# A change to a kernel

A Trainium2 kernel in raw Bass. Each change is traced through the code before it is run; then its result is given, and at the end why.

## The inputs

From the reference program:

~~~python
kernel_name = 'mk_decoder_postln_d4_seqx_r4_60b82e'
~~~

The reference program's inputs, by name, type and shape:

~~~text
x: float32 [8, 100, 256]
ctx_1024: float32 [8, 361, 256]
mask_SxS_bc0: bool [100, 100]
mask_Bx1xSxS2_ik0: int32 [8, 1, 100, 361]
L0_attn_Wq: float32 [256, 256]
L0_attn_Wk: float32 [256, 256]
L0_attn_Wv: float32 [256, 256]
L0_attn_Wo: float32 [256, 256]
L0_xattn_Wq: float32 [256, 256]
L0_xattn_bq: float32 [256]
L0_xattn_Wk: float32 [256, 256]
L0_xattn_bk: float32 [256]
L0_xattn_Wv: float32 [256, 256]
L0_xattn_bv: float32 [256]
L0_xattn_Wp: float32 [256, 256]
L0_xattn_bp: float32 [256]
L0_ffn_weight: float32 [256, 256]
L0_ffn_ln_gamma: float32 [256]
L0_ffn_ln_beta: float32 [256]
L1_attn_w_in: float32 [1024, 256]
L1_attn_w_conv: float32 [512, 1, 4]
L1_attn_w_xproj: float32 [96, 512]
L1_attn_w_dt: float32 [512, 64]
L1_attn_b_dt: float32 [512]
L1_attn_A_log: float32 [512, 16]
L1_attn_D: float32 [512]
L1_attn_w_out: float32 [256, 512]
L1_xattn_Wq: float32 [256, 1024]
L1_xattn_bq: float32 [1024]
L1_xattn_Wk: float32 [256, 1024]
L1_xattn_bk: float32 [1024]
L1_xattn_Wv: float32 [256, 1024]
L1_xattn_bv: float32 [1024]
L1_xattn_Wo: float32 [1024, 256]
L1_xattn_bo: float32 [256]
L1_ffn_wq: float32 [256, 256]
L1_ffn_wk: float32 [256, 256]
L1_ffn_wv: float32 [256, 256]
L1_ffn_wp: float32 [256, 256]
L1_ffn_wo: float32 [256, 256]
L1_ffn_ln1_g: float32 [256]
L1_ffn_ln1_b: float32 [256]
L1_ffn_ln2_g: float32 [256]
L1_ffn_ln2_b: float32 [256]
L1_ffn_sel_w: float32 [256, 32]
L1_ffn_keys: float32 [32, 256, 128]
L1_ffn_values: float32 [32, 128, 256]
L2_attn_norm_w: float32 [256]
L2_attn_Wq: float32 [256, 256]
L2_attn_Wk: float32 [256, 256]
L2_attn_Wv: float32 [256, 256]
L2_attn_Wbeta: float32 [8, 256]
L2_attn_bbeta: float32 [8]
L2_attn_Wig: float32 [8, 256]
L2_attn_big: float32 [8]
L2_attn_Wog: float32 [8, 256]
L2_attn_bog: float32 [8]
L2_attn_Wout: float32 [256, 256]
L2_attn_bout: float32 [256]
L2_xattn_Wq: float32 [256, 256]
L2_xattn_Wk: float32 [256, 256]
L2_xattn_Wv: float32 [256, 256]
L2_xattn_hist_W: float32 [256, 512]
L2_xattn_hist_b: float32 [512]
L2_xattn_hist_ln_g: float32 [512]
L2_xattn_hist_ln_b: float32 [512]
L2_xattn_ctx_W1: float32 [512, 128]
L2_xattn_ctx_b1: float32 [128]
L2_xattn_ctx_W2: float32 [128, 1]
L2_xattn_ctx_b2: float32 [1]
L2_xattn_kg_W1: float32 [512, 256]
L2_xattn_kg_b1: float32 [256]
L2_xattn_kg_ln_g: float32 [256]
L2_xattn_kg_ln_b: float32 [256]
L2_xattn_kg_W2: float32 [256, 144]
L2_xattn_kg_b2: float32 [144]
L2_xattn_proj_W: float32 [256, 256]
L2_xattn_proj_b: float32 [256]
L2_ffn_gate_w: float32 [15, 256]
L2_ffn_fc1_w: float32 [15, 512, 256]
L2_ffn_fc1_b: float32 [15, 512]
L2_ffn_geglu_mult: float32 [15, 256]
L2_ffn_fc2_w: float32 [15, 256, 256]
L2_ffn_fc2_b: float32 [15, 256]
L2_ffn_s_fc1_w: float32 [1024, 256]
L2_ffn_s_fc1_b: float32 [1024]
L2_ffn_s_geglu_mult: float32 [512]
L2_ffn_s_fc2_w: float32 [256, 512]
L2_ffn_s_fc2_b: float32 [256]
L3_attn_wqk: float32 [256, 256]
L3_attn_wov: float32 [256, 256]
L3_xattn_W_q: float32 [256, 256]
L3_xattn_W_k: float32 [256, 256]
L3_xattn_W_v: float32 [256, 256]
L3_xattn_W_o: float32 [256, 256]
L3_ffn_g_shared: float32 [256]
L3_ffn_W1_s: float32 [2, 256, 1024]
L3_ffn_b1_s: float32 [2, 1024]
L3_ffn_W2_s: float32 [2, 1024, 256]
L3_ffn_b2_s: float32 [2, 256]
L3_ffn_g_routed: float32 [256]
L3_ffn_W1_r: float32 [8, 256, 1024]
L3_ffn_b1_r: float32 [8, 1024]
L3_ffn_W2_r: float32 [8, 1024, 256]
L3_ffn_b2_r: float32 [8, 256]
L3_ffn_centroids: float32 [256, 8]
~~~

## The kernel

This version passes the check below. Parts that the changes do not touch are left out, as marked.

~~~python
from collections import namedtuple
from contextlib import ExitStack, contextmanager
import numpy as np
import concourse.bass as bass
import concourse.mybir as mybir
F32 = mybir.dt.float32
F32R = mybir.dt.float32r
I32 = mybir.dt.int32
U8 = mybir.dt.uint8
ALU = mybir.AluOpType
ACT = mybir.ActivationFunctionType
AX = mybir.AxisListType
B, S, D = 8, 100, 256
KEYS = 361
P = 128
# ... lines 16 to 71 left out
def norm_sum_vector(dve, st, s, y, x_b, bias, j=0):
# ... lines 73 to 80 left out
def norm_stats_vector(dve, st, s, j=0):
# ... lines 82 to 84 left out
def normalise_vector(dve, st, s, j=0, gain=None, shift=None):
# ... lines 86 to 96 left out
def rstd_pool(pool, st, s, j=0, eps=1e-5):
# ... lines 98 to 101 left out
def store_pool(pool, st, s, x_b, j=0):
    pool.wait_ge(s.xnew_ready, j + 1)
    pool.tensor_copy(x_b, st.xnew[:, j, :]).then_inc(s.x_stored, 1)
def turn_tensor(pe, st, s, bank, j=0):
    pe.wait_ge(s.xnew_ready, j + 1)
    for k in range(KT):
        last = pe.transpose(st.ps[:, bank, k * S:(k + 1) * S], st.xnew[:, j, k * P:(k + 1) * P], st.ident[0:S, 0:S])
    last.then_inc(s.xnew_turned, 1)
def store_scalar(act, st, s, bank, xt_b, j=0):
# ... lines 111 to 113 left out
    def sb(n, shape):
        return ctx.enter_context(nc.sbuf_tensor(f"{name}_{n}", shape, F32))
    wide = State()
    wide.ps, wide.ident, wide.minus_half, wide.xnew = st.ps, st.ident, st.minus_half, st.X
# ... lines 118 to 128 left out
def attention(nc, st, name, heads, hd, cross, w, bias=None, plus_one=False, mask=None, mask_dram=None,
# ... lines 130 to 144 left out
    bias = bias or {}
    masked = mask is not None or mask_dram is not None or bd is not None or conv is not None
    xT = st.XT if xT is None else xT
    head_mask = st.head_mask[hd] if hpt > 1 else None
# ... lines 149 to 171 left out
        for i, (kind, part) in enumerate(parts):
# ... lines 173 to 176 left out
    with ExitStack() as ctx:
        def sb(n, shape, dt=F32):
            return ctx.enter_context(nc.sbuf_tensor(f"{name}_{n}", shape, dt))
# ... lines 180 to 184 left out
        kT = sb("kT", [P, 2, nf, nk]) if not own else None
# ... lines 186 to 212 left out
        sems = ["xcur_ready", "ctx_ready", "kern_ready", "side_ready", "side_copied0", "side_copied1", "q_rotated", "k_rotated", "rope_step",
# ... lines 214 to 216 left out
        with turns_of(nc, B // per_turn) as turn, stage_sems(nc, sems + NORM_SEMS, looped=B > per_turn) as s, nc.Block(no_gpsimd_drain=True) as block:
# ... lines 218 to 233 left out
            def score_tile(n):
# ... lines 235 to 437 left out
            def _(act):
                def copy_out(x):
                    kind, j, part = x
                    bank = side_bank(x)
                    act.wait_ge(s.side_ready, place[x] + 1)
                    tiles = lambda n: st.ps[:, bank, 0:n * S].rearrange("p (m t) -> p m t", m=n)
                    if kind in ("q", "rq"):
                        if j >= 2 and hpt > 1:
                            act.wait_ge(s.q_spread, (j - 1) * nf)
                        step = act.activation((q_sb if kind == "q" else rq_sb)[:, j % 2, part:part + qper, :], tiles(qper), ACT.Copy, scale=scale)
                    elif kind in ("k", "rk"):
                        to = (kT if kind == "k" else rk_sb)[:, j % 2, part, :]
                        if rope and j >= 2:
                            act.wait_ge(s.k_rotated, j - 1)
                        if "k" in bias:
                            step = act.activation(to, st.ps[:, bank, 0:nk], ACT.Identity, bias=bias["k"][:, part:part + 1])
                        else:
                            step = act.activation(to, st.ps[:, bank, 0:nk], ACT.Copy)
                    elif kind == "v":
                        t, col = part
                        rows = min(krows, nk - t * krows)
                        step = act.activation(vals[0:rows, j % nv, t, col:col + vw], st.ps[0:rows, bank, 0:vw], ACT.Copy)
                    elif kind == "turn_o":
                        n = min(4, nf - part)
                        step = act.activation(oT[:, j % 2, part:part + n, :], tiles(n), ACT.Copy)
                    elif kind == "turn_x":
                        step = act.activation(inner.turned[:, :, batch(j), :] if inner else st.XT[:, :, batch(j), :], tiles(KT), ACT.Copy)
                    step.then_inc(side_copied[place[x] % 2], 1)
# ... lines 466 to 496 left out
            def _(dve):
                def copy_out(x):
                    kind, j, part = x
                    bank = side_bank(x)
                    dve.wait_ge(s.side_ready, place[x] + 1)
                    copied = side_copied[place[x] % 2]
                    if kind == "q":
                        if j >= 2 and hpt > 1:
                            dve.wait_ge(s.q_spread, (j - 1) * nf)
                        dve.scalar_tensor_tensor(q_sb[:, j % 2, part:part + qper, :], st.ps[:, bank, 0:qper * S].rearrange("p (m t) -> p m t", m=qper),
                                                 scale, bias["q"][:, part:part + qper].unsqueeze(2).to_broadcast([P, qper, S]),
                                                 ALU.mult, ALU.add).then_inc(copied, 1)
                    elif kind == "v":
                        t, col = part
                        rows = min(krows, nk - t * krows)
                        dve.tensor_tensor(vals[0:rows, j % nv, t, col:col + vw], st.ps[0:rows, bank, 0:vw], bias["v"][0:rows, col:col + vw],
                                          ALU.add).then_inc(copied, 1)
                    else:
                        resid = norm.resid[:, j, :]
                        if "o" in bias:
                            dve.wait_ge(s.bias_added, j + 1)
                        dve.tensor_tensor(resid, st.ps[0:S, bank, 0:D], resid if "o" in bias else x_b(j), ALU.add).then_inc(copied, 1)
                        dve.wait_ge(copied, place[x] // 2 + 1)
                        norm_stats_vector(dve, norm, s, j)
# ... lines 521 to 601 left out
SLOT = 32
def quad_attention(nc, st, name, w, bias=None, plus_one=False, rope=None, mask_dram=None):
    H, HD = 16, 16
# ... lines 605 to 607 left out
    S_BANK, T_BANK, O_BANK, SIDE = 0, 4, 6, 7
    HALF = B // 2
    with ExitStack() as ctx:
        def sb(n, shape, dt=F32):
            return ctx.enter_context(nc.sbuf_tensor(f"{name}_{n}", shape, dt))
        norm = all_batches(nc, ctx, st, f"{name}_heads")
        q_pad = sb("q_pad", [P, 2, KT, B, S])
        kT = sb("kT", [P, 2, KT, KEYS])
# ... lines 616 to 628 left out
        sems = ["vals_set", "probs_set", "shift_set", "x_biased",
# ... lines 630 to 633 left out
        with stage_sems(nc, sems + NORM_SEMS) as s, nc.Block(no_gpsimd_drain=True) as block:
# ... lines 635 to 637 left out
            pair_tile = lambda a: st.ps[0:S, S_BANK + 2 * a:S_BANK + 2 * a + 2, 0:KEYS]
# ... lines 639 to 732 left out
            def _(pe):
# ... lines 734 to 774 left out
                def scores(h):
# ... lines 776 to 791 left out
                    for r in (2 * a, 2 * a + 1):
                        group = slice(SLOT * r, SLOT * (r + 1))
                        last = pe.matmul(score_bank(r), q_pad[group, par, m, j, :], kT[group, j % 2, m, :], start=True, stop=True,
                                         tile_position=(SLOT * r, 0))
# ... lines 796 to 848 left out
            def _(act):
                def copy_out(x):
                    kind, j, part = x
                    if kind == "k":
                        act.wait_ge(s.k_ready, KT * j + part + 1)
                        ps = st.ps[:, front_bank(kind, j, part), 0:KEYS]
                        if bias:
                            step = act.activation(kT[:, j % 2, part, :], ps, ACT.Identity, bias=bias["k"][:, part:part + 1])
                        else:
                            step = act.activation(kT[:, j % 2, part, :], ps, ACT.Copy)
                        step.then_inc(s.k_copied, 1)
                    elif kind == "rk":
                        act.wait_ge(s.rk_ready, KT * j + part + 1)
                        if j > 0:
                            act.wait_ge(s.rope_step, 3 * (KT * (j - 1) + part + 1))
                        act.activation(rk_sb[:, part, :], st.ps[:, front_bank(kind, j, part), 0:KEYS], ACT.Copy).then_inc(s.rk_copied, 1)
                    elif kind == "inv":
                        act.wait_ge(s.inv_spread, j + 1)
                        act.activation(r_sb[:, j % 2, :], side[:, 0:KT * S], ACT.Copy).then_inc(s.inv_copied, 1)
                    elif kind == "turn_x":
                        act.wait_ge(s.xnew_turned, j + 1)
                        act.activation(st.XT[:, :, j, :], side[:, 0:KT * S].rearrange("p (k t) -> p k t", k=KT), ACT.Copy).then_inc(s.x_stored, 1)
                def exponentials(h):
                    n, a = divmod(h, 2)
                    act.wait_ge(s.max_ready if mask_dram is None else s.masked_ready, h + 1)
                    if h == 0:
                        act.wait_ge(s.probs_set, 1)
# ... lines 876 to 905 left out
            def _(dve):
                def copy_out(x):
                    kind, j, part = x
                    if kind in ("q", "rq") and rope:
# ... lines 910 to 913 left out
                        if kind == "q":
                            dve.wait_ge(s.q_ready, i + 1)
                            dve.tensor_tensor(by_batch(q_turned[:, part, :]), ps, wide(rope.cos), ALU.mult).then_inc(s.q_cos, 1)
                        else:
# ... lines 918 to 921 left out
                            dve.tensor_tensor(by_batch(q_turned[:, part, :]), by_batch(q_turned[:, part, :]), out, ALU.add).then_inc(s.q_sum, 1)
                            dve.wait_ge(s.q_sum, i + 1)
                            for par in range(2):
                                dve.tensor_scalar(q_pad[:, par, part, j * HALF:(j + 1) * HALF, :], by_batch(q_turned[:, part, :]),
                                                  st.quarter16[:, par:par + 1], -1.0, ALU.mult, ALU.mult).then_inc(s.q_copied, 1)
                    elif kind == "q":
                        dve.wait_ge(s.q_ready, KT * j + part + 1)
                        ps = st.ps[:, front_bank(kind, j, part), 0:HALF * S].rearrange("p (b t) -> p b t", t=S)
                        for par in range(2):
# ... lines 931 to 935 left out
                            step.then_inc(s.q_copied, 1)
                    elif kind == "v":
                        dve.wait_ge(s.v_ready, T * j + part + 1)
# ... lines 939 to 947 left out
                        step.then_inc(s.v_copied, 1)
                    elif kind == "y":
                        dve.wait_ge(s.y_ready, j + 1)
                        if bias:
                            dve.wait_ge(s.x_biased, j + 1)
# ... lines 953 to 955 left out
                def maxima(h):
                    n, a = divmod(h, 2)
                    dve.wait_ge(s.scores_ready, h + 1)
# ... lines 959 to 975 left out
                    dve.tensor_reduce(nmax[:, n % 2, 2 * a:2 * a + 2], pair_tile(a), AX.X, ALU.max, negate=True).then_inc(s.max_ready, 1)
# ... lines 977 to 1020 left out
def self_heads(nc, st, name, w, bias=None, mask=None, conv=None, xT=None, inner=None, between=None):
    H, HD = 16, 16
# ... lines 1023 to 1028 left out
    with ExitStack() as ctx:
        def sb(n, shape, dt=F32):
            return ctx.enter_context(nc.sbuf_tensor(f"{name}_{n}", shape, dt))
        norm = all_batches(nc, ctx, st, f"{name}_heads")
        q_pad = sb("q_pad", [P, 2, KT, B, S])
        kT = sb("kT", [P, KT, B, S])
# ... lines 1035 to 1048 left out
        sems = ["vals_set", "kept_set", "x_biased", "q_ready", "q_even_copied", "q_odd_copied", "k_ready", "k_copied", "v_ready", "v_copied",
# ... lines 1050 to 1053 left out
        with stage_sems(nc, sems + NORM_SEMS) as s, nc.Block(no_gpsimd_drain=True) as block:
# ... lines 1055 to 1073 left out
            def wait_side(pe, x):
# ... lines 1075 to 1079 left out
                if kind == "k":
                    pe.wait_ge(s.k_copied, KT * j + part + 1)
                elif kind == "v":
                    pe.wait_ge(s.v_copied, j + 1)
# ... lines 1084 to 1125 left out
            def _(pool):
# ... lines 1127 to 1129 left out
                if bias is not None:
                    for j in range(B):
                        pool.tensor_tensor(norm.resid[:, j, :], x_b(j), bias, ALU.add).then_inc(s.x_biased, 1)
                for j in range(B):
# ... lines 1134 to 1136 left out
                    pool.tensor_copy(rinv_wide[:, j % 2, :].rearrange("q (h d) -> q h d", d=HD),
                                     rinv[:, j, :].unsqueeze(2).to_broadcast([S, H, HD])).then_inc(s.inv_widened, 1)
# ... lines 1139 to 1144 left out
            def _(pe):
                def project(kind, j, part):
                    bank = front_bank(kind, j, part)
                    if kind in ("q", "k"):
# ... lines 1149 to 1151 left out
                        last.then_inc(s.q_ready if kind == "q" else s.k_ready, 1)
                    else:
                        for k in range(KT):
                            last = pe.matmul(st.ps[0:S, bank, 0:D], xT[:, k, j, :], w.v[:, k, :], start=(k == 0), stop=(k == KT - 1))
                        last.then_inc(s.v_ready, 1)
# ... lines 1157 to 1175 left out
                def positions(part):
# ... lines 1177 to 1188 left out
                    for par in range(2):
                        for i in range(2):
                            r = 2 * (q % 2) + i
                            group = slice(SLOT * r, SLOT * (r + 1))
# ... lines 1193 to 1195 left out
                def scores(j):
# ... lines 1197 to 1199 left out
                    if j == 0:
                        pe.wait_ge(s.v_copied, 1)
                    if j % HALF == 0:
                        pe.wait_ge(s.k_copied, KT * (j // HALF + 1))
# ... lines 1204 to 1207 left out
                    for n in range(G):
                        m, par = divmod(n, 2)
                        for r in range(G):
                            group = slice(SLOT * r, SLOT * (r + 1))
                            last = pe.matmul(score_bank(r)[:, n, :], q_pad[group, par, m, j, :], kT[group, m, j, :], start=True, stop=True,
                                             tile_position=(SLOT * r, 0))
                    last.then_inc(s.scores_ready, 1)
# ... lines 1215 to 1235 left out
                def values(j):
                    pe.wait_ge(s.even_copied, 2 * j + 2)
                    pe.wait_ge(s.odd_copied, 2 * j + 2)
                    pe.wait_ge(s.v_copied, j + 1)
# ... lines 1240 to 1252 left out
                if between:
                    pe.wait_ge(s.k_copied, KT)
# ... lines 1255 to 1305 left out
            def _(act):
                def copy_q(j):
                    act.wait_ge(s.q_ready, KT * j + 2)
# ... lines 1309 to 1311 left out
                def copy_out(kind, j, part=0):
                    if kind == "k":
                        act.wait_ge(s.k_ready, KT * j + part + 1)
                        act.activation(kT[:, part, j * HALF:(j + 1) * HALF, :].rearrange("p b t -> p (b t)"),
                                       st.ps[:, front_bank("k", j, part), 0:HALF * S], ACT.Copy).then_inc(s.k_copied, 1)
                    elif kind == "inv":
                        act.wait_ge(s.inv_spread, j + 1)
                        act.activation(r_sb[:, j % 2, :], side[:, 0:KT * S], ACT.Copy).then_inc(s.inv_copied, 1)
                    else:
                        act.wait_ge(s.xnew_turned, j + 1)
                        act.activation(inner.turned[:, :, j, :] if inner else st.XT[:, :, j, :], side[:, 0:KT * S].rearrange("p (k t) -> p k t", k=KT), ACT.Copy).then_inc(s.x_stored, 1)
# ... lines 1323 to 1342 left out
                for part in range(KT):
                    copy_out("k", 0, part)
# ... lines 1345 to 1348 left out
                for j in range(B + 2):
# ... lines 1350 to 1360 left out
                    if 1 <= j <= B:
                        copy_out("inv", j - 1)
# ... lines 1363 to 1372 left out
                    if j < KT:
                        copy_out("k", 1, j)
# ... lines 1375 to 1380 left out
                    if j >= 2:
                        copy_out("turn_x", j - 2)
            @block.vector
            def _(dve):
                def copy_q(j):
                    dve.wait_ge(s.q_ready, KT * j + 1)
# ... lines 1387 to 1393 left out
                def copy_values(j):
                    dve.wait_ge(s.v_ready, j + 1)
# ... lines 1396 to 1399 left out
                    heads = lambda t: t.rearrange("k (g c d) -> k g c d", c=2, d=HD)
                    dve.tensor_copy(vals[:, j % 2, :, 0:4:3, :], heads(st.ps[0:S, front_bank("v", j, 0), 0:D])).then_inc(s.v_copied, 1)
                def keep(g):
                    j, r = divmod(g, G)
                    dve.wait_ge(s.scores_ready, j + 1)
# ... lines 1405 to 1409 left out
                def maxima(g):
                    j, r = divmod(g, G)
                    if conv:
                        dve.wait_ge(s.conv_ready, g + 1)
                    else:
                        dve.wait_ge(s.scores_ready, j + 1)
# ... lines 1416 to 1427 left out
                def copy_turned(g):
                    j, r = divmod(g, G)
# ... lines 1430 to 1440 left out
                def add_output(j):
                    dve.wait_ge(s.y_ready, j + 1)
                    if bias is not None:
                        dve.wait_ge(s.x_biased, j + 1)
# ... lines 1445 to 1496 left out
                    if conv and j < B:
                        maxima(G * j + 3)
                    if not conv and 1 <= j <= B:
                        outputs(j - 1)
def wide_heads(nc, st, name, w, bias):
# ... lines 1502 to 1508 stand in the diff
    halves = 2 * B
    items = {p: [[], [], []] for p in range(-3, pairs + 2 * PAIRS)}
    for p in range(2, pairs):
        items[p - 2][0].append(("k", p, 0))
    for half in range(1, halves):
        for t in range(T):
            items[PER_HALF * half - 2 + t][1].append(("v", half, t))
    for jj in range(1, B // 2):
        for g in range(PER_HALF):
            items[PAIRS * (2 * jj - 1) + 2 * g + 2][2].append(("q", jj, g))
    for j in range(B):
        items[PAIRS * (j + 1) + 5][2].append(("y", j, 0))
        items[PAIRS * (j + 1) + 7][2].append(("turn_x", j, 0))
    last_slot = max(p for p in items if any(items[p]))
    front = [("q", 0, g) for g in range(PER_HALF)] + [("k", 0, 0), ("k", 1, 0)] + [("v", 0, t) for t in range(T)]
    side_order = front + [x for p in range(last_slot + 1) for part in items[p] for x in part]
    place = {x: c for c, x in enumerate(side_order)}
    side_bank = lambda x: SIDE + place[x] % SIDES
    with ExitStack() as ctx:
# ... lines 1528 to 1535 stand in the diff
        nmax = sb("nmax", [S, 2, 2])
        rsum, rinv = sb("rsum", [S, 2, 2]), sb("rinv", [S, 2, 2])
        o_norm = sb("o_norm", [P, 2, PAIRS * S])
        bias_rows = sb("bias_rows", [S, D])
        k_high, v_high = sb("k_high", [P, KT, PAIRS * P]), sb("v_high", [P, KT, PAIRS * P])
# ... lines 1541 to 1552 stand in the diff
                if place[x] < SIDES:
                    return
                kind, n, part = side_order[place[x] - SIDES]
# ... lines 1556 to 1562 stand in the diff
                    pe.wait_ge(s.y_added, n + 1)
                else:
                    pe.wait_ge(s.x_stored, n + 1)
            @block.gpsimd
            def _(pool):
# ... lines 1568 to 1578 stand in the diff
                    kind, n, part = x
                    bank = side_bank(x)
                    wait_side(pe, x)
                    if kind == "q":
                        for i in range(2):
                            m = 2 * part + i
# ... lines 1585 to 1587 left out
                        last.then_inc(s.q_ready, 1)
                    elif kind == "k":
                        j, m = divmod(n, PAIRS)
                        if n == 0 or m == PER_HALF and j == 0:
                            pe.wait_ge(s.k_low_set, m // PER_HALF + 1)
# ... lines 1593 to 1599 left out
                        last.then_inc(s.k_ready, 1)
                    elif kind == "v":
                        j, u = divmod(n, 2)
                        wide = rows[part] + 1
                        at = slice(part * KROWS, part * KROWS + wide)
# ... lines 1605 to 1613 left out
                        last.then_inc(s.v_ready, 1)
                    elif kind == "y":
                        pe.wait_ge(s.o_copied, 2 * n + 2)
                        for m in range(PAIRS):
                            last = pe.matmul(st.ps[0:S, bank, 0:D], o_norm[:, n % 2, m * S:(m + 1) * S], w.o[:, m, :], start=(m == 0), stop=(m == PAIRS - 1))
                        last.then_inc(s.y_ready, 1)
                    else:
                        pe.wait_ge(s.xnew_ready, n + 1)
                        for k in range(KT):
                            last = pe.transpose(st.ps[:, bank, k * S:(k + 1) * S], st.X[:, n, k * P:(k + 1) * P], st.ident[0:S, 0:S])
# ... lines 1624 to 1638 stand in the diff
                        pe.wait_ge(s.scaled, 2 * p + i + 1)
                        if p > 0:
                            pe.wait_ge((s.even_copied, s.odd_copied)[i], p)
                        for t in range(T):
                            last = pe.transpose(turned_tile(i)[:, t * S:(t + 1) * S], probs[:, p % 3, i, t * KROWS:(t + 1) * KROWS], st.ident[0:S, 0:S])
                        last.then_inc(s.turned, 1)
                def values(p):
                    half, i = divmod(p, PER_HALF)
                    pe.wait_ge(s.even_copied, p + 1)
                    pe.wait_ge(s.odd_copied, p + 1)
                    if i == 0:
                        pe.wait_ge(s.v_copied, T * (half + 1))
                        if half > 0:
                            pe.wait_ge(s.o_copied, half)
                    for t in range(T):
                        for r in range(2):
                            last = pe.matmul(o_tile[HD * r:HD * (r + 1), i * S:(i + 1) * S], vals[0:rows[t], half % 2, t, i * P + r * HD:i * P + (r + 1) * HD],
                                             probsT[0:rows[t], p % 2, r, t * S:(t + 1) * S], start=(t == 0), stop=(t == T - 1), tile_position=(0, HD * r))
                    last.then_inc(s.values_done, 1)
                for m in range(PAIRS):
                    last = pe.matmul(st.ps[0:S, 0, 0:D], bias["v"][:, m:m + 1].to_broadcast([P, S]), w.o[:, m, :], start=(m == 0), stop=(m == PAIRS - 1))
                last.then_inc(s.bias_made, 1)
# ... lines 1661 to 1676 left out
            def _(act):
                def copy_out(x):
                    kind, n, part = x
                    bank = side_bank(x)
                    if kind == "k":
                        j, m = divmod(n, PAIRS)
# ... lines 1683 to 1689 stand in the diff
                def exponentials(p):
                    j, m = divmod(p, PAIRS)
                    act.wait_ge(s.max_ready, p + 1)
                    if p == 0:
                        act.wait_ge(s.probs_set, 1)
                    if p >= 3:
                        act.wait_ge(s.turned, 2 * (p - 2))
                    for i in range(2):
                        if p >= 2 and i == 0:
                            act.wait_ge(s.inv_ready, p - 1)
                        last = act.activation(probs[:, p % 3, i, 0:KEYS], pair_tile[:, i, :], ACT.Exp, bias=nmax[:, p % 2, i:i + 1],
# ... lines 1701 to 1707 left out
                def copy_outputs(half):
                    act.wait_ge(s.values_done, PER_HALF * (half + 1))
                    if half >= 4:
                        act.wait_ge(s.y_ready, half // 2 - 1)
                    act.activation(o_norm[:, half // 2 % 2, half % 2 * PER_HALF * S:(half % 2 + 1) * PER_HALF * S], o_tile, ACT.Copy).then_inc(s.o_copied, 1)
                def cut_context(j):
                    if j >= 2:
                        act.wait_ge(s.k_ready, PAIRS * (j - 1))
                        act.wait_ge(s.v_ready, T * 2 * (j - 1))
# ... lines 1717 to 1724 left out
                for x in front:
                    copy_out(x)
                for p in range(last_slot + 1):
                    if p < pairs:
                        exponentials(p)
                    for x in items[p][0]:
                        copy_out(x)
                    if 0 <= p - 2 < pairs:
                        copy_turned(p - 2)
                    if 0 <= p - 3 < pairs and (p - 3) % PER_HALF == PER_HALF - 1:
                        copy_outputs((p - 3) // PER_HALF)
                    if p % PAIRS == 2 and p // PAIRS + 1 < B:
                        cut_context(p // PAIRS + 1)
                    for x in items[p][1] + items[p][2]:
                        copy_out(x)
            @block.vector
            def _(dve):
                def copy_out(x):
                    kind, n, part = x
# ... lines 1744 to 1755 stand in the diff
                            dve.wait_ge(s.values_done, PER_HALF * (n - 1))
                        dve.tensor_copy(vals[0:rows[part], n % 2, part, :], st.ps[0:rows[part], bank, 0:VW]).then_inc(s.v_copied, 1)
                    elif kind == "y":
                        dve.wait_ge(s.y_ready, n + 1)
                        dve.wait_ge(s.x_biased, n + 1)
                        dve.tensor_tensor(norm.resid[:, n, :], st.ps[0:S, bank, 0:D], norm.resid[:, n, :], ALU.add).then_inc(s.y_added, 1)
                        dve.wait_ge(s.y_added, n + 1)
                        norm_stats_vector(dve, norm, s, n)
                def maxima(p):
                    dve.wait_ge(s.scores_ready, p + 1)
                    if p >= 2:
                        dve.wait_ge(s.exp_done, p - 1)
                    dve.tensor_reduce(nmax[:, p % 2, :], pair_tile, AX.X, ALU.max, negate=True).then_inc(s.max_ready, 1)
# ... lines 1769 to 1781 left out
                def rest_of_context(j):
                    dve.wait_ge(s.x_high_set, j + 1)
                    if j >= 2:
                        dve.wait_ge(s.k_ready, PAIRS * (j - 1))
                        dve.wait_ge(s.v_ready, T * 2 * (j - 1))
                    dve.tensor_tensor(r(x_low[:, j % 2, :, 0:KEYS]), st.ctxT[:, j], x_high[:, j % 2, :, 0:KEYS], ALU.subtract).then_inc(s.x_low_set, 1)
                def rest_of_weights(low, high, w_all, u, cut, done):
                    part = slice(u * VW, (u + 1) * VW)
                    dve.wait_ge(cut, u + 1)
                    dve.tensor_tensor(r(low[:, :, part]), w_all[:, :, part], high[:, :, part], ALU.subtract).then_inc(done, 1)
                rest_of_context(0)
                for u in range(2):
                    rest_of_weights(k_low, k_high, w.k, u, s.k_high_set, s.k_low_set)
                    rest_of_weights(v_low, v_high, w.v, u, s.v_high_set, s.v_low_set)
                dve.wait_ge(s.bias_made, 1)
                dve.tensor_tensor(bias_rows[:], st.ps[0:S, 0, 0:D], bias["o"][0:S, :], ALU.add).then_inc(s.bias_ready, 1)
                for x in front:
                    copy_out(x)
# ... lines 1800 to 1805 stand in the diff
                        scale(p - 1)
                    if p % PAIRS == 2 and p // PAIRS + 1 < B:
                        rest_of_context(p // PAIRS + 1)
                    for x in items[p][1] + items[p][2]:
                        copy_out(x)
                    if p % PAIRS == 6 and p > PAIRS:
                        normalise_vector(dve, norm, s, p // PAIRS - 1)
def l0_ffn(nc, st, dram):
    QB, EPS, LN_EPS = 128.0, 1e-5, 1e-3
    ROUND = 12582912.0
    wt = st.w["f2w"]
    with ExitStack() as ctx:
        def sb(n, shape, dt=F32):
            return ctx.enter_context(nc.sbuf_tensor(f"l0f_{n}", shape, dt))
# ... lines 1820 to 1826 left out
        with stage_sems(nc, ["ones_set", "wabs_ready", "wsum_ready", "beta_step", "stats_done", "mv_done",
# ... lines 1828 to 1844 left out
            def _(dve):
# ... lines 1846 to 1862 left out
                dve.tensor_scalar(wt, wt, ROUND, None, ALU.subtract).then_inc(s.wq_step, 1)
                dve.wait_ge(s.rstd_done, 1)
                for b in range(B):
                    dve.tensor_scalar(xq[:, b, :], st.X[:, b, :], mv[:, b, 0:1], rstd[:, b:b + 1],
                                      ALU.subtract, ALU.mult).then_inc(s.norm_done, 1)
# ... lines 1868 to 1917 left out
def l1_attn(nc, st, dram):
# ... lines 1919 to 1928 left out
    with ExitStack() as ctx:
        def sb(n, shape, dt=F32):
            return ctx.enter_context(nc.sbuf_tensor(f"l1a_{n}", shape, dt))
# ... lines 1932 to 1935 left out
        with ExitStack() as ctx2:
# ... lines 1937 to 1941 left out
            with stage_sems(nc, ["hpad_zero", "proj_ready", "hs_raw", "gate_done", "conv_step", "hs_done", "xdbl_ready",
# ... lines 1943 to 1979 left out
                def _(act):
# ... lines 1981 to 1997 left out
                    for m in range(M):
# ... lines 1999 to 2002 left out
                        act.activation(by_bank(vraw), ps, ACT.Identity, bias=st.w["m_bdt"][:, m:m + 1]).then_inc(s.v_done, 1)
# ... lines 2004 to 2010 left out
                def _(dve):
# ... lines 2012 to 2019 left out
                    for m in range(M):
                        rest = er[:, m, :]
                        dve.wait_ge(s.exp_done, m + 1)
                        dve.tensor_scalar(rest, ev[:, m, :], 1.0, 1.0, ALU.add, ALU.subtract).then_inc(s.sp_step, 1)
                        dve.wait_ge(s.sp_step, 3 * m + 1)
                        dve.tensor_tensor(rest, ev[:, m, :], rest, ALU.subtract).then_inc(s.sp_step, 1)
# ... lines 2026 to 2172 left out
        def sb(n, shape):
            return ctx.enter_context(nc.sbuf_tensor(f"{name}_{n}", shape, F32))
# ... lines 2175 to 2225 left out
def experts(nc, st, name, kind, units, weights_in, gate, gate_row, inputs, b2, routed=None):
# ... lines 2227 to 2235 left out
    with ExitStack() as ctx:
        def sb(n, shape, dt=F32):
            return ctx.enter_context(nc.sbuf_tensor(f"{name}_{n}", shape, dt))
# ... lines 2239 to 2247 left out
        sems = ["gates_stored", "weights_loaded0", "weights_loaded1", "gates_loaded0", "gates_loaded1", "biases_copied", "w1_cut", "w2_cut",
                "w1_split", "w2_split", "x_cut", "x_split", "g_ready", "h_ready", "gelu_done", "prod_done", "hg_gated", "hg_cut", "hg_ready",
                "y_done", "y_copied"]
        with stage_sems(nc, sems) as s, nc.Block(no_gpsimd_drain=True) as block:
# ... lines 2252 to 2304 left out
            if len(inputs) > 1:
                @block.gpsimd
                def _(pool):
                    for n, (_, x) in enumerate(inputs[1:], 1):
                        pool.wait_ge(s.x_cut, n + 1)
                        pool.wait_ge(s.x_split, n)
                        pool.tensor_tensor(x_low[n][:].bitcast(F32R), x, x_high[n][:], ALU.subtract).then_inc(s.x_split, 1)
# ... lines 2312 to 2365 left out
            def rest_first(dve, u, sl):
                dve.wait_ge(s.w1_cut, u + 1)
                dve.tensor_tensor(w_low[sl][:, 0:off2].bitcast(F32R), landing[sl][:, 0:off2], w_high[sl][:, 0:off2], ALU.subtract).then_inc(s.w1_split, 1)
            def rest_second(dve, u, sl):
                dve.wait_ge(s.w2_cut, u + 1)
                dve.tensor_tensor(w_low[sl][:, off2:offb].bitcast(F32R), landing[sl][:, off2:offb], w_high[sl][:, off2:offb],
                                  ALU.subtract).then_inc(s.w2_split, 1)
# ... lines 2373 to 2397 left out
            def _(dve):
                rest_first(dve, 0, 0)
                for n, (_, x) in enumerate(inputs):
                    dve.tensor_copy(x_high[n][:].bitcast(F32R), x).then_inc(s.x_cut, 1)
                    if n == 0:
                        dve.wait_ge(s.x_cut, 1)
                        dve.tensor_tensor(x_low[0][:].bitcast(F32R), x, x_high[0][:], ALU.subtract).then_inc(s.x_split, 1)
                rest_second(dve, 0, 0)
                def body(i, _):
                    for c, sl, t in tiles_of(i):
# ... lines 2408 to 2432 left out
                        dve.tensor_tensor(hg_low[:, t, :].bitcast(F32R), hg[:, t, :], hg_high[:, t, :], ALU.subtract).then_inc(s.hg_ready, 1)
# ... lines 2434 to 2439 left out
def experts_tail(nc, st, name, out=None):
# ... lines 2441 to 2474 left out
GATHER_LAG, ROW_SLOTS = 3, 6
# ... lines 2476 to 2478 left out
        def sb(n, shape, dt=F32):
            return ctx.enter_context(nc.sbuf_tensor(f"{name}_{n}", shape, dt))
# ... lines 2481 to 2487 left out
        self.before, self.ones = sb("before", [S, S]), sb("ones", [S, S])
# ... lines 2489 to 2584 left out
def routed_experts(nc, st, routes, gain):
# ... lines 2586 to 2590 left out
    with ExitStack() as ctx:
        def sb(n, shape, dt=F32):
            return ctx.enter_context(nc.sbuf_tensor(f"{name}_routed_{n}", shape, dt))
# ... lines 2594 to 2599 left out
        sems = [f"rows_loaded{i}" for i in range(ROW_SLOTS)] + ["x_turned", "x_cut", "x_split", "w1_cut", "w1_split", "w2_cut", "w2_split",
                "h_ready", "gelu_done", "h_cut", "h_split", "second_done", "y_copied"]
        with stage_sems(nc, sems) as s, nc.Block(no_gpsimd_drain=True) as block:
# ... lines 2603 to 2741 left out
def routed_tail(nc, st, routes, out=None):
# ... lines 2743 to 2798 left out
def l2_ffn(nc, st, dram):
    E, TOP, EPS = 15, 3, 1e-20
    with ExitStack() as ctx:
        sb = lambda n, shape: ctx.enter_context(nc.sbuf_tensor(f"l2f_{n}", shape, F32))
        st.yT = sb("yT", [P, KT, TOK])
# ... lines 2804 to 2848 left out
def l3_ffn(nc, st, dram):
    E, TOP, EPS = 8, 2, float(np.finfo(np.float32).eps)
    with ExitStack() as ctx:
        sb = lambda n, shape: ctx.enter_context(nc.sbuf_tensor(f"l3f_{n}", shape, F32))
        st.yT = sb("yT", [P, KT, TOK])
# ... lines 2854 to 2858 left out
        with ExitStack() as ctx2:
# ... lines 2860 to 2862 left out
            sems = ["sq_ready", "ms_ready", "rms_ready", "xn_ready", "xn_turned", "xs_done", "twice_done"]
# ... lines 2864 to 2922 left out
def l1_ffn(nc, st, dram):
    E, TOP, H = 32, 4, 16
# ... lines 2925 to 2929 left out
        sb = lambda n, shape: ctx.enter_context(nc.sbuf_tensor(f"l1f_{n}", shape, F32))
# ... lines 2931 to 2972 left out
        st.yT = sb("yT", [P, KT, TOK])
# ... lines 2974 to 2999 left out
def l2_attn(nc, st, dram):
    H, HD, EPS = 8, 32, 1e-6
# ... lines 3002 to 3009 left out
    with ExitStack() as ctx:
        def sb(n, shape):
            return ctx.enter_context(nc.sbuf_tensor(f"l2a_{n}", shape, F32))
# ... lines 3013 to 3023 left out
        sems = ["sq_ready", "ms_ready", "rms_ready", "h_ready", "h_turned", "hT_ready", "vg_ready", "qk_ready", "rqk_ready",
                "vg_done", "gates_done", "qk_done", "rope_step", "rotated", "beta_turned", "beta_done", "f_ready",
                "entries_ready", "decay_ready", "scores_ready", "weighed_ready", "heads_done", "o_ready", "o_turned", "oT_ready"]
        with nc.Fori(0, B // TURN) as turn, stage_sems(nc, sems + NORM_SEMS, looped=True) as s, nc.Block() as block:
# ... lines 3028 to 3046 left out
            def _(pe):
# ... lines 3048 to 3078 left out
                for first in range(0, TURN, 2):
                    pe.wait_ge(s.decay_ready, 2 * (first + 2))
                    for j in range(first, first + 2):
                        for m in range(KT):
                            at = (KT * (j - first) + m) * S
                            for r in range(HPT):
                                group = slice(HD * r, HD * (r + 1))
                                last = pe.matmul(st.ps[0:S, 2 * first + r, at:at + S], qk[group, KT + m, j, :], qk[group, m, j, :], start=True, stop=True,
                                                 tile_position=(HD * r, 0))
# ... lines 3088 to 3162 left out
def l2_xattn(nc, st, dram):
    H, C, TAPS, NT, EPS = 16, 512, 9, 3, 1e-5
# ... lines 3165 to 3172 left out
    with ExitStack() as ctx:
        sb = lambda n, shape, dt=F32: ctx.enter_context(nc.sbuf_tensor(f"l2x_{n}", shape, dt))
        keep, mask_add = sb("keep", [S, S]), sb("mask_add", [S, S])
        with ExitStack() as ctx2:
# ... lines 3177 to 3189 left out
            sems = ["zeros_set", "zeros_stored", "ones_set", "w2_widened", "w_summed", "w_scaled", "w_centred", "b_summed", "b_spread", "b_scaled", "b_centred",
                    "eh_ready", "eh_copied", "squared", "half_summed", "sq_summed", "var_ready", "var_copied", "rstd_done", "rstd_widened", "rstd_spread",
                    "normed", "eh_done", "g1_ready", "g1_done", "aw_ready", "aw_copied", "aw_max", "aw_exp", "cc_summed", "inverted", "cc_done"]
            with stage_sems(nc, sems) as s, nc.Block(no_gpsimd_drain=True) as block:
# ... lines 3194 to 3276 left out
                def _(act):
                    def copy_out(n, c):
                        act.wait_ge(s.eh_ready, CT * n + c + 1)
                        if n == 0 and c == 0:
                            act.wait_ge(s.b_centred, 1)
                        if n >= KEPT and c == 0:
                            act.wait_ge(s.cc_summed, CT * (n - KEPT + 1))
                        act.activation(buf(n)[:, c, :], st.ps[:, c, 0:KEYS], ACT.Identity, bias=b_centred[:, c:c + 1]).then_inc(s.eh_copied, 1)
# ... lines 3285 to 3380 left out
            sems = ["k1_ready", "kp_step", "kvar_done", "krstd_done", "kp_normed", "kp_done", "kp_turned", "kpT_done", "k2_ready", "kern_step",
# ... lines 3382 to 3501 left out
    sw, sb, sm = a["L2_ffn_s_fc1_w"], a["L2_ffn_s_fc1_b"], a["L2_ffn_s_geglu_mult"]
# ... lines 3503 to 3586 left out
    st = State()
    with ExitStack() as ctx:
        def sb(n, shape, dt=F32):
            return ctx.enter_context(nc.sbuf_tensor(n, shape, dt))
        st.X = sb("X", [S, B, D])
        st.XT = sb("XT", [P, KT, B, S])
        st.ctxT = sb("ctxT", [P, B, KT, KEYS])
        st.ps = ctx.enter_context(nc.psum_tensor("ps", [P, 8, BANK], F32))
        st.resid, st.xnew = sb("resid", [S, TURN, D]), sb("xnew", [S, TURN, D])
        st.stats, st.meanvar = sb("stats", [S, TURN, 6]), sb("meanvar", [S, TURN, 2])
        st.vareps, st.rstd = sb("vareps", [S, TURN]), sb("rstd", [S, TURN])
        st.minus_half = sb("minus_half", [P, 1])
        st.tables = sb("tables_sb", [P, sum(n for _, n in TABLES)])
        ends = np.cumsum([n for _, n in TABLES])
        st.ident, st.causal, st.causal_high, heads16, heads64, st.quarter16, st.minus_quarter16 = (st.tables[:, int(end) - n:int(end)] for (_, n), end in zip(TABLES, ends))
        st.head_mask = {16: heads16, 64: heads64}
        st.w = {}
# ... lines 3604 to 3617 left out
        st.routing = [ctx.enter_context(nc.semaphore(f"routing{i}")) for i in range(4 + Routes.SLOTS)]
        st.x_out, st.out = ctx.enter_context(nc.semaphore("x_out")), out
# ... lines 3620 to 3657 left out
    bias = {n: st.w["a1b" + n] for n in "qkvo"}
    quad_attention(nc, st, "l0x", weights(st, "a1"), bias=bias, plus_one=True)
def l1_xattn(nc, st, dram):
    bias = scaled_query_bias(nc, st, "a4", 0.125)
# ... lines 3662 to 3687 left out
~~~

## The check

Each version is built for the chip and then run in the instruction-level simulator with its race detector on. The run must end, and the outputs must be finite and agree with the reference within bounds. A version can fail by a data race, a semaphore race, a deadlock, NaN or inf, wrong values, a read of memory that it has not written, or a refusal by the build. The simulator fills memory that was never written with NaN and refuses most reads of bytes that still belong to an earlier tile.

## Change 1, to the kernel above

~~~diff
--- before.py
+++ after.py
@@ -1502,7 +1502,8 @@
     H, HD, PAIRS, T = 16, 64, 8, 3
     rows = [min(KROWS, KEYS - t * KROWS) for t in range(T)]
     T_BANK, O_BANK, SIDE, SIDES = 2, 4, 5, 3
-    K_RING = 4
+    QK = KEYS + 1
+    K_RING = 3
     PER_HALF = PAIRS // 2
     VW = PER_HALF * P
     pairs = B * PAIRS
@@ -1528,8 +1529,9 @@
         def sb(n, shape, dt=F32):
             return ctx.enter_context(nc.sbuf_tensor(f"{name}_{n}", shape, dt))
         norm = all_batches(nc, ctx, st, f"{name}_heads")
-        qT = sb("qT", [P, PAIRS, 2, S])
-        kT = sb("kT", [P, K_RING, KEYS])
+        q_sum = sb("q_sum", [P, 4 * S])
+        q_high, q_low = sb("q_high", [P, PAIRS, 2, S]), sb("q_low", [P, PAIRS, 2, S])
+        kT_high, kT_low = sb("kT_high", [P, K_RING, KEYS + 1]), sb("kT_low", [P, K_RING, KEYS + 1])
         vals = sb("vals", [KROWS, 2, T, VW])
         probs = sb("probs", [S, 3, 2, T * KROWS])
         probsT = sb("probsT", [KROWS, 2, 2, T * S])
@@ -1541,12 +1543,13 @@
         k_low, v_low = sb("k_low", [P, KT, PAIRS * P]), sb("v_low", [P, KT, PAIRS * P])
         x_high, x_low = sb("x_high", [P, 2, KT, KEYS + 1]), sb("x_low", [P, 2, KT, KEYS + 1])
         r = lambda ap: ap.bitcast(F32R)
-        sems = ["probs_set", "bias_made", "bias_ready", "x_biased", "q_ready", "q_copied", "k_ready", "k_copied", "v_ready", "v_copied",
+        sems = ["probs_set", "bias_made", "bias_ready", "x_biased", "q_ready", "q_copied", "q_cut", "q_split", "k_ready", "k_copied", "k_split", "kT_spare_set", "v_ready", "v_copied",
                 "scores_ready", "max_ready", "exp_done", "turned", "even_copied", "odd_copied", "values_done", "o_copied",
                 "inv_ready", "scaled", "y_added", "spare_set", "k_high_set", "k_low_set", "v_high_set", "v_low_set", "x_high_set", "x_low_set"]
         with stage_sems(nc, sems + NORM_SEMS) as s, nc.Block(no_gpsimd_drain=True) as block:
             x_b = lambda j: st.X[:, j, :]
             pair_tile = st.ps[0:S, 0:2, 0:KEYS]
+            score_tile = st.ps[0:S, 0:2, 0:QK]
             turned_tile = lambda i: st.ps[0:KROWS, T_BANK + i, 0:T * S]
             o_tile = st.ps[:, O_BANK, 0:PER_HALF * S]
             def wait_side(pe, x):
@@ -1556,7 +1559,7 @@
                 if kind == "q":
                     pe.wait_ge(s.q_copied, PER_HALF * n + part + 1)
                 elif kind == "k":
-                    pe.wait_ge(s.k_copied, n + 1)
+                    pe.wait_ge(s.k_split, n + 1)
                 elif kind == "v":
                     pe.wait_ge(s.v_copied, T * n + part + 1)
                 elif kind == "y":
@@ -1568,11 +1571,27 @@
                 pool.tensor_copy(r(x_high[:, :, :, KEYS]), st.head_mask[64].unsqueeze(1).to_broadcast([P, 2, KT])).then_inc(s.spare_set, 1)
                 pool.tensor_copy(r(x_low[:, :, :, KEYS]), st.head_mask[64].unsqueeze(1).to_broadcast([P, 2, KT])).then_inc(s.spare_set, 1)
                 pool.memset(probs[:], 0.0).then_inc(s.probs_set, 1)
+                pool.tensor_copy(r(kT_high[:, :, KEYS]), st.head_mask[64][:, 0:1].to_broadcast([P, K_RING])).then_inc(s.kT_spare_set, 1)
+                pool.tensor_copy(r(kT_low[:, :, KEYS]), st.head_mask[64][:, 0:1].to_broadcast([P, K_RING])).then_inc(s.kT_spare_set, 1)
                 pool.wait_ge(s.bias_ready, 1)
                 for j in range(B):
                     pool.tensor_tensor(norm.resid[:, j, :], x_b(j), bias_rows[:], ALU.add).then_inc(s.x_biased, 1)
+                def split_queries(n):
+                    jj, g = divmod(n, PER_HALF)
+                    pool.wait_ge(s.q_cut, n + 1)
+                    pool.tensor_tensor(r(q_low[:, 2 * g:2 * g + 2].rearrange("p m b t -> p (m b t)")), q_sum[:],
+                                       q_high[:, 2 * g:2 * g + 2].rearrange("p m b t -> p (m b t)"), ALU.subtract).then_inc(s.q_split, 1)
+                for n in range(PER_HALF):
+                    split_queries(n)
                 for j in range(B):
+                    ahead = PER_HALF * (j // 2 + 1) if j % 2 == 0 and j // 2 + 1 < B // 2 else None
+                    if ahead:
+                        split_queries(ahead)
+                        split_queries(ahead + 1)
                     rstd_pool(pool, norm, s, j)
+                    if ahead:
+                        split_queries(ahead + 2)
+                        split_queries(ahead + 3)
             @block.tensor
             def _(pe):
                 def on_the_side(x):
@@ -1624,15 +1643,23 @@
                         last.then_inc(s.xnew_turned, 1)
                 def scores(p):
                     j, m = divmod(p, PAIRS)
-                    pe.wait_ge(s.k_copied, p + 1)
-                    pe.wait_ge(s.q_copied, PER_HALF * (j // 2) + m // 2 + 1)
+                    pe.wait_ge(s.k_split, p + 1)
+                    pe.wait_ge(s.q_split, PER_HALF * (j // 2) + m // 2 + 1)
+                    if p == 0:
+                        pe.wait_ge(s.kT_spare_set, 2)
                     if p == 0:
                         pe.wait_ge(s.bias_ready, 1)
                     else:
                         pe.wait_ge(s.exp_done, p)
                     for i in range(2):
                         group = slice(HD * i, HD * (i + 1))
-                        last = pe.matmul(pair_tile[:, i, :], qT[group, m, j % 2, :], kT[group, p % K_RING, :], start=True, stop=True, tile_position=(HD * i, 0))
+                        pe.matmul(score_tile[:, i, :], r(q_high[group, m, j % 2, :]), r(kT_high[group, p % K_RING, :]), start=True, stop=False, tile_position=(HD * i, 0))
+                    for i in range(2):
+                        group = slice(HD * i, HD * (i + 1))
+                        pe.matmul(score_tile[:, i, :], r(q_high[group, m, j % 2, :]), r(kT_low[group, p % K_RING, :]), start=False, stop=False, tile_position=(HD * i, 0))
+                    for i in range(2):
+                        group = slice(HD * i, HD * (i + 1))
+                        last = pe.matmul(score_tile[:, i, :], r(q_low[group, m, j % 2, :]), r(kT_high[group, p % K_RING, :]), start=False, stop=True, tile_position=(HD * i, 0))
                     last.then_inc(s.scores_ready, 1)
                 def turn(p):
                     for i in range(2):
@@ -1683,7 +1710,13 @@
                         act.wait_ge(s.k_ready, n + 1)
                         if n >= K_RING:
                             act.wait_ge(s.scores_ready, n - K_RING + 1)
-                        act.activation(kT[:, n % K_RING, :], st.ps[:, bank, 0:KEYS], ACT.Identity, bias=bias["k"][:, m:m + 1]).then_inc(s.k_copied, 1)
+                        act.activation(r(kT_high[:, n % K_RING, 0:KEYS]), st.ps[:, bank, 0:KEYS], ACT.Identity, bias=bias["k"][:, m:m + 1]).then_inc(s.k_copied, 1)
+                    elif kind == "q":
+                        i = PER_HALF * n + part
+                        act.wait_ge(s.q_copied, i + 1)
+                        if n > 0:
+                            act.wait_ge(s.scores_ready, PAIRS * (2 * n - 1) + 2 * part + 2)
+                        act.activation(r(q_high[:, 2 * part:2 * part + 2].rearrange("p m b t -> p (m b t)")), q_sum[:], ACT.Copy).then_inc(s.q_cut, 1)
                     elif kind == "turn_x":
                         act.wait_ge(s.xnew_turned, n + 1)
                         act.activation(st.XT[:, :, n, :], st.ps[:, bank, 0:KT * S].rearrange("p (k t) -> p k t", k=KT), ACT.Copy).then_inc(s.x_stored, 1)
@@ -1744,12 +1777,19 @@
                     bank = side_bank(x)
                     if kind == "q":
                         dve.wait_ge(s.q_ready, PER_HALF * n + part + 1)
-                        if n > 0:
-                            dve.wait_ge(s.scores_ready, PAIRS * (2 * n - 1) + 2 * part + 2)
-                        dve.scalar_tensor_tensor(qT[:, 2 * part:2 * part + 2, :, :].rearrange("p m b t -> p m (b t)"),
+                        if PER_HALF * n + part >= 1:
+                            dve.wait_ge(s.q_split, PER_HALF * n + part)
+                        dve.scalar_tensor_tensor(q_sum[:].rearrange("p (m t) -> p m t", m=2),
                                                  st.ps[:, bank, 0:4 * S].rearrange("p (m t) -> p m t", m=2), 0.125,
                                                  bias["q"][:, 2 * part:2 * part + 2].unsqueeze(2).to_broadcast([P, 2, 2 * S]),
                                                  ALU.mult, ALU.add).then_inc(s.q_copied, 1)
+                    elif kind == "k":
+                        j, m = divmod(n, PAIRS)
+                        dve.wait_ge(s.k_copied, n + 1)
+                        if n >= K_RING:
+                            dve.wait_ge(s.scores_ready, n - K_RING + 1)
+                        dve.scalar_tensor_tensor(r(kT_low[:, n % K_RING, 0:KEYS]), st.ps[:, bank, 0:KEYS], bias["k"][:, m:m + 1], kT_high[:, n % K_RING, 0:KEYS],
+                                                 ALU.add, ALU.subtract).then_inc(s.k_split, 1)
                     elif kind == "v":
                         dve.wait_ge(s.v_ready, T * n + part + 1)
                         if n >= 2:
@@ -1800,6 +1840,8 @@
                 for p in range(last_slot + 1):
                     if p < pairs:
                         maxima(p)
+                    for x in items[p][0]:
+                        copy_out(x)
                     if 0 <= p - 2 < pairs:
                         copy_turned(p - 2)
                     if 0 <= p - 1 < pairs:
~~~

### Trace

Step 1, the diff in order.
- `wide_heads` constants: adds `QK = KEYS + 1` (362), and `K_RING` goes from 4 to 3.
- Buffers: `qT` and `kT` go. `q_sum` [128,400], `q_high`/`q_low` [128,8,2,100] and `kT_high`/`kT_low` [128,3,362] come.
- Semaphores: adds `q_cut`, `q_split`, `k_split`, `kT_spare_set`. `score_tile` is banks 0-1, columns 0:362.
- `wait_side`: the k case now waits on `k_split`.
- Pool: two spare-column copies, then `split_queries` for n=0..3, then four at each of j=0, 2 and 4 around `rstd_pool`.
- PE `scores`: six F32R matmuls in place of two fp32 ones, with new waits.
- ACT `copy_out`: k writes `kT_high`; a new q case writes `q_high`.
- DVE `copy_out`: q writes `q_sum`; a new k case writes `kT_low`. The main loop now handles `items[p][0]`.

Step 2, PSUM groups of `scores`. Does a second `start=True` clear another open group? Half i=0 writes bank 0 from rows 0-63, and half i=1 writes bank 1 from rows 64-127. Each bank gets one start, one middle and one stop. The Trainium skill (PSUM page) limits the cleared zero region to the bank holding the output, so the two interleaved groups are independent. The two row tiles never share a bank. 362 fp32 is 1448 bytes, inside 2 KiB. The increment on the last matmul covers all six, since matmuls complete in program order.

Step 3, the 362nd column. Who writes column 361 before PE reads it? Pool writes `r(kT_high[:, :, KEYS])` and `r(kT_low[:, :, KEYS])`, both with `kT_spare_set` increments, and PE waits for 2 at p=0. ACT and DVE write only `0:KEYS`, so all three ring slots keep the spare. `head_mask[64]` broadcasts to [P,2,KT] in the neighbouring line, so `[:, 0:1]` broadcast to [P,3] fits. The result lands in column 361 of `score_tile`; `maxima` and the exponentials read `pair_tile`, 0:361. Nothing unwritten is read.

Step 4, the q chain by hand. Take i=0: DVE writes `q_sum` and `q_copied` becomes 1. ACT waits 1, copies to `q_high`, and `q_cut` becomes 1. Pool waits 1, subtracts, and `q_split` becomes 1. Take i=1: DVE waits `q_split` 1 before rewriting `q_sum`, which orders both ACT's read and Pool's read before the rewrite. The shapes are 400 elements each side. At i=4 (n=1, part 0) ACT waits `scores_ready` 10, meaning pairs 0..9; heads m=0,1 of batch 1 are pairs 8 and 9, the last users of that `q_high` piece. Pool's `q_low` write follows ACT through `q_cut`. Pool's older read of `q_high` is ordered too, because those scores waited on `q_split`. The last, i=15 (n=3, part 3), waits 8*5+8=48, which is pair 47, batch 5, m=7. All accesses are ordered.

Step 5, the k ring of three. k(3) goes to slot 0. ACT waits `scores_ready` 1, so pair 0 has read slot 0, and those scores had waited `k_split` 1, so DVE's read of `kT_high` slot 0 is over. DVE waits `k_copied` 4 before reading the same PSUM bank and the new `kT_high`. Thus ACT and DVE never read that bank together. PE reuses it only after `k_split`, the later of the two readers. Middle: k(32) waits 30. Last: k(63) is at slot 61 and waits 61. Scores for p-1 and p-2 use the other two slots.

Step 6, front order. Does DVE in `front` meet k before ACT can deliver it? ACT's order is q0..q3, k0, k1; DVE's is q0..q3, k0, k1, v0..v2. PE k0 (place 4) needs the bank of place 1, q1 copied. v t=1 (place 7) needs `k_split` 1, and v t=2 needs 2. Both are issued by DVE before its v copies. Pool reaches `split_queries(0)` after `bias_ready`, which DVE raises before `front`. No cycle.

Step 7, the main loop. DVE at p now blocks on k(p+2) before `copy_turned(p-2)` and `scale(p-1)`. Could PE need one of those before it issues k(p+2)? PE's loop order is left out. ACT's printed order is `exponentials(p)`, k(p+2), `copy_turned(p-2)`. If PE put `turn(p-1)` or `values(p-2)` ahead of k(p+2), it would wait for `even_copied` and `odd_copied` of pair p-2. If either copy is ACT's, it stands behind k(p+2) in ACT's queue, and the earlier version would already hang. `turn(p-2)` needs only work from slot p-1. `exponentials(p)` needs `inv_ready` p-1, raised from pair p-2's work in DVE's earlier slot if `scale` raises it; those lines are left out. With that, the added block closes no cycle that the printed lines show.

Step 8, ACT's new stop at q. At slot 10, ACT waits for DVE's q(1,0). DVE first needs k(12) and `rest_of_context(2)`, whose producers `copy_out` k and `cut_context(2)` precede q in ACT's slot 10. Anything PE might want from ACT's slot 11 needs `max_ready` 12, which stands behind DVE's slot-10 q in either version. So the stop adds no new loop.

Step 9, Pool's order against the others. At j=0, `ahead`=4: splits 4 and 5 come from slots 10 and 12, `rstd_pool(0)` follows y(0) at slot 13, and splits 6 and 7 are at slots 14 and 16. DVE's q(1,2) at slot 14 needs `q_split` 6, already served; `normalise_vector` 0 at p=14 needs rstd 0, served before split 6. At j=2: 26, 28, then 29, then 30, 32. At j=4: 42, 44, 45, 46, 48. At j=6 `6//2+1 < 4` is false. Odd j have only rstd, at 21, 37, 53. Sixteen splits in all match scores' largest wait, 4*3+3+1=16. The order agrees at each stage.

Step 10, operands and arithmetic. Pool touches only SBUF. DVE's k instruction has one PSUM tensor, one SBUF tensor and a [P,1] scalar, computing (ps+bias)-high, the correct rest. Every F32R matmul operand is written through `r(...)`. The product omits only low*low. The name `r` is shadowed only inside `values`, as a local. The Trainium skill does not state any bar on F32R with a 64-row tile; its note on float32r concerns the column group alone.

Step 11, space. Removed are 6400+5776=12176 bytes; added are 1600+12800+8688=23088. Growth is 10912 bytes per partition. The weights and several buffers are left out, so the total cannot be formed; a refusal for space stays possible but unshown.

Step 12, weighing. No fault was found in order, groups or initial values. The riskiest new access is DVE's second read of the k side bank and its write of `kT_low`, closed by `dve.wait_ge(s.k_copied, n + 1)` together with PE's `pe.wait_ge(s.k_split, n + 1)`. The leftover risks are the unseen space total, then PE's unseen loop order. The forecast is a pass.

Verdict before the run: it passes the check (chance of passing: 82 in 100).

### Result

The version passed the check. It also gave the right result on a Trainium2 chip.

## Why change 1 passed

A near version deadlocked:

~~~text
DeadlockException: Deadlock detected!
simulate(): machine quiescent with 30 timeline(s) still parked — deadlock:
  core 0 I-10070: parked on SemWait { wait: SyncWait { sync_type: semaphore, id: 130, ant_name: Some("q_copied"), wait_mode: sem_ge_imm, wait_value: Some(6), wait_reg: None }, receive_overhead_ns: 4 }
  core 0 I-10980: parked on SemWait { wait: SyncWait { sync_type: semaphore, id: 132, ant_name: Some("q_split"), wait_mode: sem_ge_imm, wait_value: Some(5), wait_reg: None }, receive_overhead_ns: 7 }
[cut]
~~~

From that version to this one:

~~~diff
--- before.py
+++ after.py
@@ -1585,8 +1585,12 @@
                     split_queries(n)
                 for j in range(B):
-                    if j % 2 == 1 and j // 2 + 1 < B // 2:
-                        for n in range(PER_HALF * (j // 2 + 1), PER_HALF * (j // 2 + 2)):
-                            split_queries(n)
+                    ahead = PER_HALF * (j // 2 + 1) if j % 2 == 0 and j // 2 + 1 < B // 2 else None
+                    if ahead:
+                        split_queries(ahead)
+                        split_queries(ahead + 1)
                     rstd_pool(pool, norm, s, j)
+                    if ahead:
+                        split_queries(ahead + 2)
+                        split_queries(ahead + 3)
             @block.tensor
             def _(pe):
~~~

The easiest place to break is Pool's order of `split_queries` against `rstd_pool`. DVE's q(1,1) is item 5, and before it rewrites the single `q_sum` it waits `q_split` 5, raised by Pool's split 4. By the `items` formulas, q(1,0) to q(1,3) stand at slots 10, 12, 14 and 16, y(0) at 13, and `normalise_vector` 0 at 14.

The near version put splits 4 to 7 into the j=1 turn, behind `rstd_pool(0)`. That rstd needs the statistics DVE makes at slot 13, behind q(1,1) at slot 12. The message's `q_split` wait of 5 is likely that DVE wait; `q_copied` 6 is likely ACT's cut of the same item, or a PE wait for its bank. The instructions are not named.

Here `split_queries(ahead)` and `split_queries(ahead + 1)` come before `rstd_pool(pool, norm, s, j)`, so slots 10, 12 and 13 proceed. Splits 6 and 7 stay after it: by the code, split 7 ahead of rstd 0 would need slot 16's q, behind the normalisation at slot 14 that needs rstd 0 (not run).

The rule comes from the code: each queue issues in order, so a producer must not stand behind work that needs its consumer.

The trace in hindsight. Step 9 decided it: it placed splits 4 and 5 before rstd 0 and splits 6 and 7 after, against slots 10, 12, 13, 14 and 16, which is the order the near version lacked. Step 9's list "at 21, 37, 53" for odd j stops short: j=7 gives 69, with no split after it.

Steps 7 and 8 leaned on left-out lines, namely PE's loop order, DVE's `scale` and ACT's `cut_context`. Step 11 could not form the space total. The pass settles that the build found room and that these orders do not hang in the simulator. The chip run gave the right result, which also settles step 10's doubt about F32R operands on 64-row tiles for this kernel.

To carry over. When a stage on one queue feeds a single-slot buffer and that queue also serves another consumer, write both queues' items in slot order and check that each wait's producer stands ahead of anything that needs the waiter's later work.
